# A change to a kernel

A Trainium2 kernel in raw Bass. Each change is traced through the code before it is run; then its result is given, and at the end why.

## The inputs

From the reference program:

~~~python
kernel_name = 'mk_flamingo_gated_d2_seqx_r8_06e8e5'
~~~

The reference program's inputs, by name, type and shape:

~~~text
x: float32 [32, 128, 128]
ctx_1024: float32 [32, 128, 128]
g_xattn: float32 [2]
g_ffn: float32 [2]
L0_xattn_Wq: float32 [128, 128]
L0_xattn_bq: float32 [128]
L0_xattn_Wk: float32 [128, 128]
L0_xattn_bk: float32 [128]
L0_xattn_Wv: float32 [128, 128]
L0_xattn_bv: float32 [128]
L0_xattn_Wo: float32 [128, 128]
L0_xattn_bo: float32 [128]
L0_ffn_Wg: float32 [128, 8]
L0_ffn_W1: float32 [8, 128, 256]
L0_ffn_W2: float32 [8, 256, 128]
L1_xattn_Wq: float32 [128, 128]
L1_xattn_Wkv: float32 [128, 256]
L1_ffn_gate_w: float32 [8, 128]
L1_ffn_w1: float32 [8, 128, 512]
L1_ffn_b1: float32 [8, 512]
L1_ffn_w2: float32 [8, 512, 128]
L1_ffn_b2: float32 [8, 128]
~~~

## The kernel

This version passes the check below. Parts that the changes do not touch are left out, as marked.

~~~python
from contextlib import ExitStack
import numpy as np
import concourse.bass as bass
from concourse import mybir
F32 = mybir.dt.float32
F16 = mybir.dt.float16
BF16 = mybir.dt.bfloat16
I32 = mybir.dt.int32
ALU = mybir.AluOpType
ACT = mybir.ActivationFunctionType
AX_X = mybir.AxisListType.X
P = 128
B = 32
D = 128
H = 16
HD = D // H
G = 4
J = 4
E = 8
T = B * P
PAIRS = B // 2
CAP = T // E
HID = (256, 512)
TILE = 256
TILES = (T // TILE + E - 1, 2 * T // TILE + E - 1)
BLOCKS = TILES[0] * (TILE // P)
REG = T + TILE
ROW = D + 4
PAD_ROW = 2 * T
LN_EPS = 1e-5
SHIFT = 16384.0
SCALE = (HD ** -0.5, D ** -0.5)
W1COLS = (HID[0], HID[1] + HID[1] // P)
WCOLS = (W1COLS[0] + HID[0], W1COLS[1] + HID[1] + D)
BITS = 2
CANDS = 2 ** BITS - 1
HIGH = 8
ROUNDS = 30 // BITS
LOW_BITS = BITS * (ROUNDS - HIGH)
GROUPS = ((0, 3), (3, 3), (6, 3), (9, 3), (12, 2), (14, 2))
NB = 6
# ... lines 42 to 98 left out
    return at, np.concatenate(cols, axis=1), rows, pads
def head(g, j):
    return 8 * (j // 2) + 2 * g + j % 2
class Chain:
    def __init__(self, engine, sem):
        self.engine, self.sem, self.before, self.n = engine, sem, 0, 0
    def mark(self, instruction):
        instruction.then_inc(self.sem, 1)
        self.n += 1
    def sync(self):
        self.engine.wait_ge(self.sem, self.before + self.n)
    def link(self, instruction):
        instruction.then_inc(self.sem, 1)
        self.n += 1
        self.engine.wait_ge(self.sem, self.before + self.n)
class Pair:
    def __init__(self, layer, quarter, r):
        self.r, self.u = r, r % 2
        self.n = quarter + (PAIRS // 4) * layer
        self.p = quarter * 4 + r
        self.g = self.n * 4 + r
        self.h = self.n * 2 + r // 2
        self.b = self.p * 2
class Group:
    def __init__(self, k):
        self.k, self.v = k, k % 2
        self.first, pairs = GROUPS[k]
        self.last = self.first + pairs - 1
        self.b, self.n = 2 * self.first, 2 * pairs
class Tile:
    def __init__(self, layer, i):
        self.i = i
        self.g = i + TILES[0] * layer
        self.u, self.t, self.f = self.g % 2, self.g % 3, self.g % 4
        self.banks = 1 + layer
        self.hb = TILES[0] * layer + i * self.banks
def program(nc, at, x_in, ctx_in, gates_in, wsq_in, wg_in, vec_in, w0_in, w1_in, const_in,
            rows_in, pads_in, out):
    normed = nc.dram_tensor("normed", [T, D], F32, kind="Internal").ap()
    xs = nc.dram_tensor("dispatched", [E * REG + E * TILE, ROW], F32, kind="Internal").ap()
    ys = [nc.dram_tensor(f"returned{k}", [rows, D], F32, kind="Internal").ap()
          for k, rows in enumerate((TILES[0] * TILE, PAD_ROW + T + 2 * E * TILE))]
    spread = nc.dram_tensor("spread", [2, 2, G, J, HD, 3, 2 * P], F16, kind="Internal").ap()
    with ExitStack() as ctx:
        ctx.enter_context(nc.allow_low_precision(reason="counts up to 32 are exact in bfloat16"))
        def sb(name, shape, dt=F32):
            return ctx.enter_context(nc.sbuf_tensor(name, shape, dt))
        X = sb("X", [P, T])
        N = sb("N", [P, B, ROW])
        QS_N2 = sb("QS_N2", [P, 8 * H * P], F16)
        N2 = QS_N2[:, 0:2 * B * D].bitcast(F32).rearrange("p (b d) -> p b d", b=B)
        CONST = sb("CONST", [P, const_in.shape[1]])
        GATES = sb("GATES", [P, 4])
        WSQ = sb("WSQ", [P, 7, D])
        WG = sb("WG", [P, 2, E])
        VEC = sb("VEC", [P, D + 3])
        LG = sb("LG", [P, B * E])
        BEFORE = sb("BEFORE", [P, P], BF16)
        ONES = sb("ONES", [P, P], BF16)
        SAME = sb("SAME", [P, P], BF16)
        ROWS = sb("ROWS", [P, 2 * B], I32)
        WALL = sb("WALL", [P, E * max(WCOLS)])
        CT = sb("CT", [P, 4, 2 * P])
        STATS = sb("STATS", [P, 2, 6])
        MV = sb("MV", [P, 2, 2, 2])
        EXPO = sb("EXPO", [P, 2])
        VE = sb("VE", [P, 2, 2])
        VE_N = sb("VE_N", [P, 2, 2])
        MINUS = sb("MINUS", [P, 2, 2])
        RSTD = sb("RSTD", [P, 2, 2])
        STATS_N = sb("STATS_N", [P, 2, 6])
        MV_N = sb("MV_N", [P, 2, 2, 2])
        RSTD_N = sb("RSTD_N", [P, 2, 2])
        OFFSET_N = sb("OFFSET_N", [P, 2, 2])
        BIAS = sb("BIAS", [P, D])
        XN = sb("XN", [P, 2, 2 * D])
        XT_HL_WR = sb("XT_HL_WR", [P, 3 * max(W1COLS)])
        XT = XT_HL_WR[:, 0:4 * D].rearrange("p (u n) -> p u n", u=2)
        HL = XT_HL_WR[:, 4 * D:12 * D].bitcast(F16).rearrange("p (u k n) -> p u k n", u=2, k=2)
        QS = QS_N2[:, 0:8 * H * P].rearrange("p (r h n) -> p r h n", r=4, h=H)
        KS = sb("KS", [P, 4, G, 2 * P], F16)
        VA = sb("VA", [P, 4, 2, H, 32])
        MX = sb("MX", [P, 2, 32])
        MH = sb("MH", [32, 2, 2, P], F16)
        PT = sb("PT", [P, 2, H, P])
        OT = sb("OT", [P, 4 * P])
        RC = sb("RC", [P, 2 * H])
        OK = sb("OK", [P, 2 * D])
        OKT = sb("OKT", [P, 2 * D])
        NT = sb("NT", [P, 2 * D])
        SHX = sb("SHX", [P, NB * E + NB])
        EXG = sb("EXG", [P, NB * E + NB])
        TOP = sb("TOP", [P, NB])
        SUMS = sb("SUMS", [P, NB])
        DEN = sb("DEN", [P, NB])
        M12 = sb("M12", [P, NB * E])
        CUM = sb("CUM", [P, NB * E])
        SH2 = sb("SH2", [P, NB * E])
        CHOICE = sb("CHOICE", [P, 2, NB * E])
        PLACED = sb("PLACED", [P, 2, NB * E])
        MASKG = sb("MASKG", [P, 2, 1 + NB, E], BF16)
        SHARE = sb("SHARE", [P, E], BF16)
        STARTF = sb("STARTF", [P, max(TILES)])
        PICK = sb("PICK", [P, 4, 2])
        PR = sb("PR", [P, B, E])
        RA = sb("RA", [P, E, B])
        RB = sb("RB", [P, E, B])
        RK = sb("RK", [P, E, B])
        RX = sb("RX", [P, 1 + E * B])
        W0 = sb("W0", [P, B])
        CUT = sb("CUT", [P, 2, B], I32)
        LIST = sb("LIST", [P, BLOCKS], I32)
        FIRST_IDS = sb("FIRST_IDS", [P, BLOCKS])
        MASK = sb("MASK", [P, E, B], BF16)
        SM = sb("SM", [P, 8, B])
        CN = sb("CN", [P, E], BF16)
        EX = sb("EX", [P, 8, E])
        PRT = PT[:, 0, 0:2, :].rearrange("p h q -> p (h q)")
        HITS = PT[:, 1, 0:2 * CANDS, :].rearrange("p h q -> p (h q)").rearrange("p (m n) -> p m n", m=CANDS)
        BITS_I = PT[:, 0, 2:4, :].rearrange("p h q -> p (h q)").bitcast(I32)
        LOW_I = PT[:, 0, 4:6, :].rearrange("p h q -> p (h q)").bitcast(I32)
        LOWS = PT[:, 0, 6:8, :].rearrange("p h q -> p (h q)")
        COUNT = sb("COUNT", [P, CANDS], BF16)
        CAND = sb("CAND", [P, CANDS])
        PRE = sb("PRE", [P, CANDS])
        PASSED = sb("PASSED", [P, CANDS])
        NPASS = sb("NPASS", [P, 1])
        FOUND = sb("FOUND", [P, 3], I32)
        THR = sb("THR", [P, E])
        SLOT = sb("SLOT", [P, 2, B], I32)
        NTM = max(TILES)
        TT = sb("TT", [P, 3, NTM, E])
        TV = sb("TV", [P, 4, NTM])
        TBL = sb("TBL", [P, 2, NTM], I32)
        CNTI = sb("CNTI", [P, E], I32)
        XG = PT[:, 0].rearrange("p h q -> p (h q)")[:, 0:6 * ROW].rearrange("p (u c w) -> p u c w", u=3, c=2)
        XGT = sb("XGT", [P, 2, TILE])
        META_ROW = sb("META_ROW", [P, 4, 2], I32)
        META_W = sb("META_W", [P, 4, 2])
        WR = XT_HL_WR[:, :].rearrange("p (u n) -> p u n", u=3)
        HT = sb("HT", [P, 2, HID[1] // P, TILE])
        YG = HT[:, :, :, :].rearrange("p u m n -> p (u m n)").rearrange("p (r c d) -> p r c d", r=8, c=2)
        POS = HT[:, :, :, :].rearrange("p u m n -> p (u m n)").bitcast(BF16).rearrange("p (b n) -> p b n", b=B)
        OWN = PT[:, 0, 8:16, :].rearrange("p h q -> p (h q)").bitcast(BF16)[:, 0:B * BLOCKS].rearrange("p (b n) -> p b n", b=B)
        IDS = PT[:, 1].rearrange("p h q -> p (h q)").bitcast(BF16)[:, 0:2 * B * BLOCKS].rearrange("p (b k n) -> p b k n", b=B, k=2)
        YS = PT[:, 1].rearrange("p h q -> p (h q)")[:, 0:8 * D].rearrange("p (u c d) -> p u c d", u=4, c=2)
        bank = [ctx.enter_context(nc.psum_tensor(f"bank{k}", [P, 512], F32)) for k in range(8)]
        ST, MB, PF, PG, PA, PO = bank[0:2], bank[2:4], bank[4], bank[5], bank[6], bank[7]
        (loaded, x_loaded, experts_loaded, cx0, cx1, x_stats, x_rstd, x_norm, front_t, front_kept, qk_done, hi_done, hl_done, v_done,
         v_kept, written0, written1, spread0, spread1, m_banks, m_read, m_t, m_split, shift0, shift1, s_banks, exp_done,
         av_done, av_kept, o_t, o_kept, ok_t, ok_kept, wo_done, x_new, x_bias, bias_done, n_stats, n_rstd, n_copied, n_t,
         n_kept, lg_done, lg_kept, dve_own, pool_own, act_own, set_dve, set_pool, shifted, exp_e, lows_cut, lows_ready, candidates, counted_act,
         mask_ready, own, ids_p, ids_b, positions, listed, list_ready, normed_kept, counted, ranked, tables_ready, scattered, pads, xg0, xg1, xg2, w_loaded, w_kept, meta,
         xg_t, xg_kept, h_done, gelu_done, y_done, y_kept, sc0, sc1, sc2, sc3, yl0, yl1, yl2, yl3, xa0, xa1, xa2, so0, so1, so2, so3, yg0, yg1, yg2, yg3, combined, stored,
         settled, g_shift, g_exp, g_mask, g_rank, g_read, g_sum, g_slot, g_weight) = (
            ctx.enter_context(nc.semaphore(n)) for n in """loaded x_loaded experts_loaded cx0 cx1 x_stats x_rstd x_norm front_t
            front_kept qk_done hi_done hl_done v_done v_kept written0 written1 spread0 spread1 m_banks m_read m_t m_split
            shift0 shift1 s_banks exp_done av_done av_kept o_t o_kept ok_t ok_kept wo_done x_new x_bias bias_done
            n_stats n_rstd n_copied n_t n_kept lg_done lg_kept dve_own pool_own act_own set_dve set_pool
            shifted exp_e lows_cut lows_ready candidates counted_act mask_ready own ids_p ids_b positions listed list_ready normed_kept counted ranked tables_ready scattered pads xg0 xg1 xg2 w_loaded w_kept
            meta xg_t xg_kept h_done gelu_done y_done y_kept sc0 sc1 sc2 sc3 yl0 yl1 yl2 yl3 xa0 xa1 xa2 so0 so1 so2 so3 yg0 yg1 yg2 yg3 combined stored settled
            g_shift g_exp g_mask g_rank g_read g_sum g_slot g_weight""".split())
        WRITTEN, SPREAD = (written0, written1), (spread0, spread1)
        SHF, CXS, XGS = (shift0, shift1), (cx0, cx1), (xg0, xg1, xg2)
        SC = (sc0, sc1, sc2, sc3)
        YL = (yl0, yl1, yl2, yl3)
        XA, SO, YGS = (xa0, xa1, xa2), (so0, so1, so2, so3), (yg0, yg1, yg2, yg3)
        def before(count):
            return max(count, 0) if isinstance(count, int) else count
        def settle(engine):
            engine.sem_inc(settled, 1)
        def const(name):
            a, b = at[name]
            return CONST[:, a:b]
        ident = const("ident")
        LOADS = 6
        FIRST = B // 4
        def pair_slots(layer, slot, entering=None):
            for p in range(-4, PAIRS + (3, 5)[layer]):
                if entering:
                    entering(p)
                slot(p, lambda d: Pair(layer, (p + d) // 4, (p + d) % 4) if 0 <= p + d < PAIRS else None)
        def group(layer, last):
            for k in range(len(GROUPS)):
                if layer == 1 and Group(k).last == last:
                    return Group(k)
        def tile_slots(layer, slot):
            n = TILES[layer]
            for i in range(-2, n + 1):
                slot(lambda d: Tile(layer, i + d) if 0 <= i + d < n else None)
        def await_rows(engine, a):
            if a.g < TILES[0]:
                engine.wait_ge(XA[a.t], 32 * (a.g // 3 + 1))
            else:
                engine.wait_ge(XGS[a.t], 16 * (a.g // 3 + 1 - len(range(a.t, TILES[0], 3))))
        def await_results(engine, a):
            turns, first = a.g // 4, len(range(a.f, TILES[0], 4))
            if turns > first:
                engine.wait_ge(SC[a.f], 32 * (turns - first))
            elif turns:
                engine.wait_ge(SO[a.f], 16 * turns)
        def batch(pair, c):
            return X[:, (pair.b + c) * D:(pair.b + c + 1) * D]
        def two(pair):
            return X[:, pair.b * D:(pair.b + 2) * D].rearrange("p (c d) -> p c d", c=2)
        block = ctx.enter_context(nc.Block())
        @block.sync
        def _(sp):
# ... lines 307 to 312 left out
            def padding(p):
                if p == 0:
                    sp.dma_start(xs[E * REG:, :], pads_in[E * TILE:, :]).then_inc(pads, 16)
            def matrices(p):
                if 2 <= p < 2 + E:
                    cols = slice((p - 2) * WCOLS[1], (p - 1) * WCOLS[1])
                    sp.dma_start(WALL[:, cols], w1_in[:, cols]).then_inc(w_loaded, 16)
            AHEAD = (PAIRS, PAIRS + 1)
            def context(n):
                sp.wait_ge(qk_done, before(n.g - 1) if n.g not in AHEAD else PAIRS)
                sp.wait_ge(v_done, before(n.g - 3))
                sp.dma_start(CT[:, n.r, :], ctx_in[:, n.b * P:(n.b + 2) * P]).then_inc(CXS[n.u], 16)
            def attention_slot(p, pair):
                if a := pair(0):
                    sp.wait_ge(m_split, a.g + 1)
# ... lines 328 to 344 left out
                    def write(part, queries, keys):
                        to = spread[f.u, 0, 0, 0, :, queries, :]
                        both = bass.AP(to.tensor, to.offset, [[row, P], [P * row + (keys - queries) * 2 * P, 2], [1, 2 * P]])
                        sp.dma_start(both, HL[:, f.u, part, :].rearrange("p (k n) -> p k n", k=2)).then_inc(WRITTEN[f.u], 16)
# ... lines 349 to 357 left out
            def first_experts():
                for i in range(TILES[0]):
                    a = Tile(0, i)
                    sp.wait_ge(y_kept, a.g + 1)
                    sp.dma_start(ys[0][i * TILE:(i + 1) * TILE, :].rearrange("(c p) d -> p c d", p=P), YS[:, a.f, :, :]).then_inc(SO[a.f], 16)
                for k in range(2):
                    context(Pair(1, 0, k))
            def second_experts():
                sp.wait_ge(tables_ready, 2)
                for e in range(E):
                    r = sp.value_load(CNTI[0:1, e:e + 1], min_val=0, max_val=T)
                    sp.dma_start(xs[bass.ds(r + e * REG, TILE), :],
                                 pads_in[e * TILE:(e + 1) * TILE, :]).then_inc(pads, 16)
                sp.wait_ge(pads, 16 * (1 + E))
                sp.wait_ge(scattered, 16 * B * 2)
                for i in range(TILES[1]):
                    a = Tile(1, i)
                    sp.wait_ge(xg_t, a.g - 2)
                    sp.wait_ge(meta, before(i - 2))
                    r = sp.value_load(TBL[0:1, 0, i:i + 1], min_val=0, max_val=E * REG + (E - 1) * TILE)
                    sp.dma_start(XG[:, a.t, :, :],
                                 xs[bass.ds(r, TILE), :].rearrange("(p c) w -> p c w", c=2)).then_inc(XGS[a.t], 16)
                for r in range(4):
                    sp.wait_ge(SC[r], 32 * len([g for g in range(TILES[0], TILES[0] + TILES[1]) if g % 4 == r]))
                for k in range(4):
                    b = slice(8 * k, 8 * k + 8)
                    y = ys[1].rearrange("(b p) d -> p b d", p=P)
                    sp.dma_start(N[:, b, 0:D], y[:, B + 8 * k:B + 8 * k + 8, :]).then_inc(YL[k], 16)
                    sp.dma_start(N2[:, b, 0:D], y[:, b, :]).then_inc(YL[k], 16)
# ... lines 387 to 390 left out
            for k in range(4):
                sp.wait_ge(combined, PAIRS + k + 1)
                sp.dma_start(out[8 * k:8 * k + 8].rearrange("b p d -> p b d"),
                             X[:, 8 * k * D:(8 * k + 8) * D].rearrange("p (b d) -> p b d", b=8)).then_inc(stored, 16)
            sp.wait_ge(stored, 64)
        @block.gpsimd
        def _(pool):
# ... lines 398 to 401 left out
            pool.wait_ge(set_pool, 2)
            for r in range(4):
                nc.gpsimd.memset(QS_N2[0:96, 2 * r * H * P:2 * (r + 1) * H * P].bitcast(F32), 0.0).then_inc(set_pool, 1)
                pool.wait_ge(set_pool, r + 3)
            pool.wait_ge(loaded, 16 * LOADS)
            def attention_slot(layer):
                def slot(p, pair):
                    n, a, z = pair(4), pair(0), pair(-2)
                    todo = stores(p) if layer == 1 else []
                    if layer == 1:
                        for ahead in (4, 5) if p == -4 else (5,):
                            if g := pair(ahead):
                                gather_results(g)
                    if layer == 1 and a and not group(1, p - 5):
                        for k, b in todo[0:1]:
                            dispatch(k, b)
                        todo = todo[1:]
                    if n:
                        pool.wait_ge(x_stats, n.g + 1)
                        pool.wait_ge(x_norm, before(n.g - 1))
                        chain.link(nc.gpsimd.tensor_scalar(out=VE[:, n.u, :], in0=MV[:, n.u, :, 1], scalar1=LN_EPS, scalar2=None, op0=ALU.add))
                        nc.gpsimd.tensor_tensor(out=RSTD[:, n.u, :], in0=VE[:, n.u, :], in1=EXPO[:, :], op=ALU.pow).then_inc(x_rstd, 1)
                    if n and layer == 0:
                        if n.p == 0:
                            pool.wait_ge(bias_done, 2)
                        pool.wait_ge(x_norm, n.g + 1)
                        nc.gpsimd.tensor_tensor(out=two(n), in0=two(n), in1=BIAS[:, :].unsqueeze(1).broadcast_to([P, 2, D]),
                                                op=ALU.add).then_inc(x_bias, 1)
                    if layer == 1 and a:
                        if d := group(1, p - 5):
                            pool.wait_ge(g_weight, d.k + 1)
                        for unit, (k, b) in zip((3, 4, 5, 6), todo):
                            pool.wait_ge(s_banks, 8 * a.g - 4 + unit + 1)
                            dispatch(k, b)
                    if layer == 1 and p == PAIRS + 1:
                        for k, b in todo[0:4]:
                            dispatch(k, b)
                        todo = todo[4:]
                    if z:
                        pool.wait_ge(n_stats, z.g + 1)
                        pool.wait_ge(n_copied, before(z.g - 1))
                        nc.gpsimd.tensor_scalar(out=MINUS[:, z.u, :], in0=MV_N[:, z.u, :, 0], scalar1=-1.0, scalar2=None, op0=ALU.mult)
                        chain.link(nc.gpsimd.tensor_scalar(out=VE_N[:, z.u, :], in0=MV_N[:, z.u, :, 1], scalar1=LN_EPS, scalar2=None, op0=ALU.add))
                        chain.link(nc.gpsimd.tensor_tensor(out=RSTD_N[:, z.u, :], in0=VE_N[:, z.u, :], in1=EXPO[:, :], op=ALU.pow))
                        nc.gpsimd.tensor_tensor(out=OFFSET_N[:, z.u, :], in0=MINUS[:, z.u, :], in1=RSTD_N[:, z.u, :],
                                                op=ALU.mult).then_inc(n_rstd, 1)
                    if not a:
                        if d := group(layer, p - 5):
                            pool.wait_ge(g_weight, d.k + 1)
                        for k, b in todo:
                            dispatch(k, b)
                return slot
            def gather_results(g):
                if g.p >= 8:
                    pool.wait_ge(combined, g.p - 7)
                for c in range(2):
                    pool.indirect_dma_start(YG[:, g.p % 8, c, :], None, ys[0][:, :],
                                            bass.IndirectOffsetOnAxis(ap=SLOT[:, 0, g.b + c:g.b + c + 1], axis=0)).then_inc(YGS[g.r], 16)
            def dispatch(k, b):
                pool.indirect_dma_start(xs[:, :], bass.IndirectOffsetOnAxis(ap=SLOT[:, k, b:b + 1], axis=0),
                                        N[:, b, :], None).then_inc(scattered, 16)
            def stores(p):
                todo = []
                for k in range(len(GROUPS)):
                    d = Group(k)
                    turn = p - d.last - 5
                    if turn in (0, 1, 2):
                        count = 2 * d.n
                        ends = (0, 2, 7, 12) if d.n == 6 else (0, count, count, count)
                        todo += [(i % 2, d.b + i // 2) for i in range(ends[turn], ends[turn + 1])]
                return todo
            def first_experts():
                pool.wait_ge(own, 1)
                nc.gpsimd.tensor_tensor(out=IDS[:, :, 1, :], in0=OWN[:, :, :], in1=const("batch").unsqueeze(2).broadcast_to([P, B, BLOCKS]),
                                        op=ALU.mult).then_inc(ids_b, 1)
                pool.wait_ge(normed_kept, 16 * PAIRS)
                pool.wait_ge(list_ready, 1)
                for i in range(TILES[0]):
                    a = Tile(0, i)
                    if a.g >= 3:
                        pool.wait_ge(xg_t, a.g - 2)
                    for c in range(2):
                        pool.indirect_dma_start(XG[:, a.t, c, 0:D], None, normed[:, :],
                                                bass.IndirectOffsetOnAxis(ap=LIST[:, 2 * i + c:2 * i + c + 1], axis=0)).then_inc(XA[a.t], 16)
                for r in range(4):
                    pool.wait_ge(SO[r], 16 * len(range(r, TILES[0], 4)))
            def second_experts():
                for i in range(TILES[1]):
                    a = Tile(1, i)
                    pool.wait_ge(y_kept, a.g + 1)
                    for c in range(2):
                        pool.indirect_dma_start(ys[1][:, :], bass.IndirectOffsetOnAxis(ap=META_ROW[:, a.f, c:c + 1], axis=0),
                                                YS[:, a.f, c, :], None).then_inc(SC[a.f], 16)
            pair_slots(0, attention_slot(0))
            first_experts()
            pair_slots(1, attention_slot(1))
            second_experts()
        @block.scalar
        def _(act):
# ... lines 501 to 508 left out
            def attention_slot(layer):
                def slot(p, pair):
                    r, f, a, b, z, y = pair(2), pair(3), pair(0), pair(-1), pair(-2), pair(-3)
                    def exponentials(x, i):
                        if x:
                            c, g = i // G, i % G
                            act.wait_ge(s_banks, 8 * x.g + i + 1)
                            if g == 0:
                                act.wait_ge(av_done, before(2 * x.g + c - 1))
                            nc.scalar.activation(PT[:, c, 4 * g:4 * g + 4, :].rearrange("p j q -> p (j q)"),
                                                 ST[i % 2][:, :], ACT.Exp, scale=SCALE[layer]).then_inc(exp_done, 1)
# ... lines 520 to 571 left out
            def values_of(a):
                blocks = VA[:, a.r, :, :, :].rearrange("p c h w -> p (c h w)").rearrange("p (k e w) -> p k e w", e=4, w=2 * HD)
                return blocks[:, :, 0:4:3, 0:HD]
            def expert_layer(layer):
# ... lines 576 to 588 left out
                def slot(tile):
                    if a := tile(1):
                        act.wait_ge(xg_t, a.g + 1)
                        act.wait_ge(h_done, before(Tile(layer, a.i - 2).hb + a.banks) if a.i >= 2 else a.hb - a.i * a.banks)
                        nc.scalar.activation(XGT[:, a.u, :], bank[4 + a.u][:, 0:TILE], ACT.Copy).then_inc(xg_kept, 1)
                    if a := tile(0):
                        act.wait_ge(y_done, before(a.g - 1))
                        if layer == 0:
                            act.wait_ge(h_done, a.hb + 1)
                            nc.scalar.activation(HT[:, a.u, 0:2, :].rearrange("p m n -> p (m n)"), bank[2 * a.u][:, :],
                                                 ACT.Gelu).then_inc(gelu_done, 1)
                        else:
                            for m in range(4):
                                if m % 2 == 0:
                                    act.wait_ge(h_done, a.hb + m // 2 + 1)
                                last = nc.scalar.activation(HT[:, a.u, m, :], bank[2 * a.u + m // 2][:, TILE * (m % 2):TILE * (m % 2) + TILE],
                                                            ACT.Gelu, bias=WR[:, a.t, HID[1] + m:HID[1] + m + 1])
                            last.then_inc(gelu_done, 1)
                tile_slots(layer, slot)
            for layer in range(2):
# ... lines 609 to 611 left out
        def _(pe):
# ... lines 613 to 616 left out
            def transpose(to, of, n=P):
                return nc.tensor.transpose(to, of, ident[0:n, 0:n])
            def attention_slot(layer):
                WQ, WK, WV = (WSQ[:, 4 * layer + k, :] for k in range(3))
                def slot(p, pair):
                    f, r, m, a, b, z, y = pair(3), pair(2), pair(1), pair(0), pair(-1), pair(-2), pair(-3)
                    def scores(x, i):
                        if x:
                            c, g = i // G, i % G
                            if i == 0:
                                pe.wait_ge(SHF[x.u], 32 * (x.h + 1))
                            pe.wait_ge(exp_done, before(8 * x.g + i - 1))
                            nc.tensor.matmul(ST[i % 2][:, :].rearrange("p (j q) -> p j q", j=J),
                                             KS[0:98, x.r, g, c * P:(c + 1) * P],
                                             QS[0:98, x.r, J * g:J * g + J, c * P:(c + 1) * P],
                                             start=True, stop=True).then_inc(s_banks, 1)
                    def scores_for_maxima(i):
                        if m:
                            c, g = i // G, i % G
                            if i == 0:
                                pe.wait_ge(SPREAD[m.u], 80 * (m.h + 1))
                            pe.wait_ge(m_read, before(8 * m.g + i - 1))
                            for j in range(J):
                                last = nc.tensor.matmul(MB[i % 2][:, j * P:(j + 1) * P],
                                                        QS[0:96, m.r, J * g + j, c * P:(c + 1) * P],
                                                        KS[0:96, m.r, g, c * P:(c + 1) * P], start=True, stop=True)
                            last.then_inc(m_banks, 1)
                    scores_for_maxima(0)
                    scores(b, 4)
                    if a:
                        pe.wait_ge(m_read, 8 * a.g + 8)
                        pe.wait_ge(hl_done, r.g + 1 if r else PAIRS * (layer + 1))
                        transpose(PG[0:32, 256:256 + P], MX[:, a.u, :]).then_inc(m_t, 1)
                    if f:
# ... lines 651 to 664 left out
                    if r:
                        pe.wait_ge(front_kept, f.g + 1 if f else r.g + 1)
                        pe.wait_ge(v_kept, r.g)
                        if y:
# ... lines 669 to 702 left out
                    if d := group(layer, p - 4):
                        pe.wait_ge(g_mask, d.k + 1)
                        pe.wait_ge(o_kept, z.g + 1 if z else 2 * PAIRS)
                        rank_group(d)
                    if z and layer == 0:
# ... lines 708 to 733 left out
                def rank_group(d):
                    n = d.n
                    to = PO[:, 0:n * E].rearrange("p (b e) -> p b e", e=E)
                    mask = MASKG[:, d.v, :, :]
                    nc.tensor.matmul(to, BEFORE[:, :], mask[:, 1:n + 1, :], start=True, stop=False)
                    nc.tensor.matmul(to, ONES[:, :], SHARE[:, :].unsqueeze(1).broadcast_to([P, n, E]), start=False, stop=False)
                    for k in range(n):
                        last = nc.tensor.matmul(to[:, k:, :], ONES[:, :],
                                                mask[:, k:k + 1, :].broadcast_to([P, n - k, E]), start=False, stop=(k == n - 1))
                    last.then_inc(g_rank, 1)
                def values(b, c):
                    pe.wait_ge(exp_done, 8 * b.g + 4 * c + 4)
                    if c == 0:
                        pe.wait_ge(v_kept, b.g + 1)
                        pe.wait_ge(av_kept, b.g)
                    for j in range(J):
                        for g in range(G):
                            last = nc.tensor.matmul(PA[32 * g:32 * g + 32, 256 * c + P * (j // 2):256 * c + P * (j // 2) + P],
                                                    VA[:, b.r, c, head(g, j), :], PT[:, c, J * g + j, :],
                                                    start=(j % 2 == 0), stop=(j % 2 == 1))
                    last.then_inc(av_done, 1)
                return slot
            def rank():
                nc.tensor.matmul(PF[:, 0:E * B], BEFORE[:, :], MASK[:, :, :].rearrange("p e b -> p (e b)"), start=True, stop=True)
                nc.tensor.matmul(PG[:, 0:E * B], ONES[:, :], MASK[:, :, :].rearrange("p e b -> p (e b)"), start=True,
                                 stop=True).then_inc(ranked, 1)
            def expert_layer(layer):
# ... lines 761 to 788 left out
                M = hid // P
                def slot(tile):
                    if a := tile(1):
                        await_rows(pe, a)
                        pe.wait_ge(xg_kept, before(a.g - 1))
                        for c in range(2):
                            last = transpose(bank[4 + a.u][:, c * P:(c + 1) * P], XG[:, a.t, c, 0:D])
                        last.then_inc(xg_t, 1)
                    if a := tile(0):
                        pe.wait_ge(xg_kept, a.g + 1)
                        pe.wait_ge(w_kept, a.g + 1)
                        pe.wait_ge(gelu_done, before(a.g - 1))
                        for m in range(M):
                            last = nc.tensor.matmul(bank[2 * a.u + m // 2][:, TILE * (m % 2):TILE * (m % 2) + TILE],
                                                    WR[:, a.t, m * P:(m + 1) * P], XGT[:, a.u, :], start=True, stop=True)
                            if m % 2:
                                last.then_inc(h_done, 1)
                    if a := tile(-1):
                        pe.wait_ge(gelu_done, a.g + 1)
                        pe.wait_ge(y_kept, before(a.g - 1))
                        r = pe.value_load(TBL[0:1, 1, a.i:a.i + 1], min_val=0, max_val=(E - 1) * WCOLS[layer])
                        for c in range(2):
                            for m in range(M):
                                last = nc.tensor.matmul(bank[6 + a.u][:, c * D:(c + 1) * D], HT[:, a.u, m, c * P:(c + 1) * P],
                                                        WALL[:, bass.ds(r + (W1COLS[layer] + m * D), D)], start=(m == 0), stop=(m == M - 1))
                        last.then_inc(y_done, 1)
                pe.wait_ge(tables_ready, layer + 1)
                tile_slots(layer, slot)
# ... lines 817 to 820 left out
        def _(dve):
            V = nc.vector
# ... lines 823 to 829 left out
            V.tensor_copy(BEFORE[:, :], const("before")).then_inc(set_dve, 1)
# ... lines 831 to 840 left out
            V.tensor_scalar(out=BIAS[:, :], in0=VEC[:, 0:D], scalar1=GATES[:, 0:1], scalar2=None,
                            op0=ALU.mult).then_inc(bias_done, 1)
            def stats(pair, tmp, mv):
                V.bn_stats(out=tmp[:, 0, :], in_=batch(pair, 0))
                link(V.bn_stats(out=tmp[:, 1, :], in_=batch(pair, 1)))
                V.bn_aggr(out=mv[:, 0, :], in_=tmp[:, 0, :])
                return V.bn_aggr(out=mv[:, 1, :], in_=tmp[:, 1, :])
            def choose(d, step):
# ... lines 849 to 855 left out
                if step == 0:
                    dve.wait_ge(lg_kept, PAIRS + d.last + 1)
                    mark(V.tensor_reduce(out=TOP[:, 0:n], in_=lg, op=ALU.max, axis=AX_X))
                if step == 1:
# ... lines 860 to 872 left out
                if step == 6:
                    V.tensor_reduce(out=SHX[:, w:w + n], in_=three(SH2), op=ALU.max, axis=AX_X).then_inc(g_shift, 1)
                if step == 7:
                    dve.wait_ge(g_shift, d.k + 1)
# ... lines 877 to 895 left out
                if step == 12:
                    dve.wait_ge(g_exp, d.k + 1)
                    dve.wait_ge(g_weight, d.k)
                    V.tensor_reduce(out=SUMS[:, 0:n], in_=three(EXG), op=ALU.add, axis=AX_X).then_inc(g_sum, 1)
                second = EXG[:, w:w + n]
                if step == 15:
# ... lines 902 to 909 left out
                if step == 19:
                    dve.wait_ge(g_slot, d.k + 1)
                    V.tensor_copy(N[:, d.b:d.b + n, D + 3], SLOT[:, 0, d.b:d.b + n]).then_inc(g_weight, 1)
                if step == 13:
                    dve.wait_ge(g_rank, d.k + 1)
                    V.tensor_tensor(out=PLACED[:, :, 0:w], in0=CHOICE[:, :, 0:w], in1=PO[:, 0:w].unsqueeze(1).broadcast_to([P, 2, w]),
                                    op=ALU.mult).then_inc(g_read, 1)
                if step == 14:
                    dve.wait_ge(g_read, d.k + 1)
                    V.tensor_reduce(out=SLOT[:, :, d.b:d.b + n], in_=PLACED[:, :, 0:w].rearrange("p k (b e) -> p k b e", e=E),
                                    op=ALU.add, axis=AX_X).then_inc(g_slot, 1)
            STEPS = ((0,), (1, 2), (3, 4), (5, 6), (7, 8, 9, 10), (11,), (13,), (14,))
            def attention_slot(layer):
                def slot(p, pair):
                    def routing(u):
                        if d := group(layer, p - 4):
                            for step in STEPS[u]:
                                choose(d, step)
                        if u == 4 and (d := group(layer, p - 5)):
                            for step in (12, 15, 16, 17, 18, 19):
                                choose(d, step)
                    m, a, b, z, f, n = pair(1), pair(0), pair(-1), pair(-2), pair(3), pair(4)
                    def maxima(i):
                        if m:
                            c, g = i // G, i % G
                            if i == 0:
                                dve.wait_ge(m_t, before(m.g - 1))
                            dve.wait_ge(m_banks, 8 * m.g + i + 1)
                            V.tensor_reduce(out=MX[:, m.u, 2 * J * g + c:2 * J * (g + 1):2],
                                            in_=MB[i % 2][:, :].rearrange("p (j k) -> p j k", j=J),
                                            op=ALU.max, axis=AX_X).then_inc(m_read, 1)
                    maxima(0)
                    if a:
                        dve.wait_ge(m_t, a.g + 1)
                        dve.wait_ge(SHF[a.u], 32 * a.h)
                        top = PG[0:32, 256:256 + P]
                        link(V.tensor_scalar(out=MH[:, a.u, 0, :], in0=top, scalar1=-1.0 / SHIFT, scalar2=None, op0=ALU.mult))
                        V.scalar_tensor_tensor(out=MH[:, a.u, 1, :], in0=top, scalar=-1.0 / SHIFT,
                                               in1=MH[:, a.u, 0, :], op0=ALU.mult, op1=ALU.subtract).then_inc(m_split, 1)
                    routing(0)
                    if n and layer == 1:
                        dve.wait_ge(YGS[n.r], 32 * (n.p // 4 + 1))
                        for c in range(2):
                            last = V.scalar_tensor_tensor(out=batch(n, c), in0=YG[:, n.p % 8, c, :], scalar=W0[:, n.b + c:n.b + c + 1],
                                                          in1=batch(n, c), op0=ALU.mult, op1=ALU.add)
                        last.then_inc(combined, 1)
                        dve.wait_ge(combined, n.p + 1)
                    maxima(1)
                    if n:
                        dve.wait_ge(x_norm, before(n.g - 1))
                        dve.wait_ge(x_stats, n.g)
# ... lines 961 to 1016 left out
            def over_b(x):
                return x.unsqueeze(2).broadcast_to([P, E, B])
            def over_e(x):
                return x.unsqueeze(1).broadcast_to([P, E, B])
            def by_row(x):
                return x.rearrange("p e b -> p b e")
            def tt(out, a, b, op):
                link(V.tensor_tensor(out=out, in0=a, in1=b, op=op))
            def ts(out, a, s1, op0, s2=None, op1=None):
                link(V.tensor_scalar(out=out, in0=a, scalar1=s1, scalar2=s2, op0=op0, **({"op1": op1} if op1 else {})))
            def reduce(out, a, op):
                link(V.tensor_reduce(out=out, in_=a, op=op, axis=AX_X))
# ... lines 1029 to 1033 left out
            def first_best(values, best):
                reduce(best, by_row(values), ALU.max)
                tt(rb, values, over_e(best), ALU.is_ge)
                tt(rb, rb, less, ALU.mult)
                reduce(sm[7], by_row(rb), ALU.min)
                V.tensor_tensor(out=mask, in0=less, in1=over_e(sm[7]), op=ALU.is_equal).then_inc(mask_ready, 1)
            def ranks(n):
                dve.wait_ge(ranked, n)
                link(V.tensor_tensor_scan(out=RX[:, 1:E * B], data0=PG[:, 0:E * B - 1], data1=const("segment")[:, 1:E * B],
                                          initial=0.0, op0=ALU.add, op1=ALU.mult))
                tt(rk.rearrange("p e b -> p (e b)"), RX[:, 0:E * B], PF[:, 0:E * B], ALU.add)
            def starts():
                steps = TT[:, 0, :, :].rearrange("p i e -> p (i e)")[:, 0:2 * E * E].rearrange("p (e k) -> p e k", e=E)
                tt(steps, ex[1].unsqueeze(2).broadcast_to([P, E, 2 * E]),
                   const("tile_steps").unsqueeze(1).broadcast_to([P, E, 2 * E]), ALU.is_gt)
                reduce(ex[2], steps, ALU.add)
                link(V.tensor_tensor_scan(out=ex[3], data0=const("segment8"), data1=ex[2], initial=0.0,
                                          op0=ALU.mult, op1=ALU.add))
                tt(ex[4], ex[3], ex[2], ALU.subtract)
# ... lines 1053 to 1057 left out
                def over_i(x):
                    return x.unsqueeze(1).broadcast_to([P, n, E])
# ... lines 1060 to 1086 left out
            def probabilities(layer):
                dve.wait_ge(lg_kept, PAIRS * (layer + 1))
                lg = LG[:, :].rearrange("p (b e) -> p b e", b=B)
                reduce(sm[0], lg, ALU.max)
                V.tensor_tensor(out=PR[:, :, :], in0=lg, in1=sm[0].unsqueeze(2).broadcast_to([P, B, E]),
                                op=ALU.subtract).then_inc(shifted, 1)
                dve.wait_ge(exp_e, layer + 1)
                reduce(sm[0], PR[:, :, :], ALU.add)
                link(V.reciprocal(sm[1], sm[0]))
                tt(PR[:, :, :], PR[:, :, :], sm[1].unsqueeze(2).broadcast_to([P, B, E]), ALU.mult)
            def route_by_experts():
# ... lines 1098 to 1138 left out
                tt(ra, pr, thr, ALU.is_gt)
                V.tensor_reduce(out=CN[:, :], in_=ra, op=ALU.add, axis=AX_X).then_inc(mask_ready, 1)
                ranks(1)
                ts(ex[0], PO[:, 0:E], -1.0, ALU.mult, float(CAP), ALU.add)
# ... lines 1143 to 1175 left out
            def expert_layer(layer):
                if layer == 0:
                    probabilities(layer)
                    dve.wait_ge(experts_loaded, 32)
                    dve.wait_ge(n_copied, PAIRS)
                    route_by_experts()
                    list_tokens()
# ... lines 1183 to 1190 left out
                def slot(tile):
                    if a := tile(2):
                        if a.i >= 3:
                            dve.wait_ge(gelu_done, a.g - 2)
                            dve.wait_ge(h_done, Tile(layer, a.i - 3).hb + a.banks)
                        r = dve.value_load(TBL[0:1, 1, a.i:a.i + 1], min_val=0, max_val=(E - 1) * W)
                        V.tensor_copy(WR[:, a.t, 0:W1COLS[layer]], WALL[:, bass.ds(r, W1COLS[layer])]).then_inc(w_kept, 1)
                    if (a := tile(1)) and layer == 1:
                        await_rows(dve, a)
                        await_results(dve, a)
                        dve.wait_ge(meta, a.i)
                        row = XG[:, a.t, :, :]
                        is_first, is_second, w1, w2 = (PICK[:, k, :] for k in range(4))
                        link(V.scalar_tensor_tensor(out=is_first, in0=row[:, :, D + 3], scalar=STARTF[:, a.i:a.i + 1],
                                                    in1=const("place"), op0=ALU.subtract, op1=ALU.is_equal))
                        V.tensor_tensor(out=w1, in0=is_first, in1=row[:, :, D + 1], op=ALU.mult)
                        link(V.tensor_scalar(out=is_second, in0=is_first, scalar1=-1.0, scalar2=1.0, op0=ALU.mult, op1=ALU.add))
                        V.scalar_tensor_tensor(out=META_ROW[:, a.f, :], in0=is_second, scalar=float(T), in1=row[:, :, D],
                                               op0=ALU.mult, op1=ALU.add)
                        link(V.tensor_tensor(out=w2, in0=is_second, in1=row[:, :, D + 2], op=ALU.mult))
                        V.tensor_tensor(out=META_W[:, a.f, :], in0=w1, in1=w2, op=ALU.add).then_inc(meta, 1)
                    if (a := tile(-1)) and layer == 0:
                        dve.wait_ge(y_done, a.g + 1)
                        await_results(dve, a)
                        V.tensor_copy(YS[:, a.f, :, :].rearrange("p c d -> p (c d)"), bank[6 + a.u][:, 0:2 * D]).then_inc(y_kept, 1)
                    if (a := tile(-1)) and layer == 1:
                        dve.wait_ge(y_done, a.g + 1)
                        dve.wait_ge(meta, a.i + 1)
                        y = bank[6 + a.u][:, 0:2 * D].rearrange("p (c d) -> p c d", c=2)
                        r = dve.value_load(TBL[0:1, 1, a.i:a.i + 1], min_val=0, max_val=(E - 1) * W)
                        link(V.tensor_tensor(out=YS[:, a.f, :, :], in0=y,
                                             in1=WALL[:, bass.ds(r + (W - D), D)].unsqueeze(1).broadcast_to([P, 2, D]), op=ALU.add))
                        for c in range(2):
                            last = V.tensor_scalar(out=YS[:, a.f, c, :], in0=YS[:, a.f, c, :], scalar1=META_W[:, a.f, c:c + 1],
                                                   scalar2=None, op0=ALU.mult)
                        last.then_inc(y_kept, 1)
                tile_slots(layer, slot)
            def combine(k):
                rows = slice(8 * k, 8 * k + 8)
                x = X[:, 8 * k * D:(8 * k + 8) * D].rearrange("p (b d) -> p b d", b=8)
                dve.wait_ge(YL[k], 32)
                link(V.tensor_tensor(out=N2[:, rows, 0:D], in0=N2[:, rows, 0:D], in1=N[:, rows, 0:D], op=ALU.add))
                V.scalar_tensor_tensor(out=x, in0=N2[:, rows, 0:D], scalar=GATES[:, 3:4], in1=x, op0=ALU.mult, op1=ALU.add).then_inc(combined, 1)
            def rest_of_x(p):
                if p == 0:
                    dve.wait_ge(x_loaded, 16)
# ... lines 1237 to 1242 left out
def kernel(x, ctx_1024, g_xattn, g_ffn, L0_xattn_Wq, L0_xattn_bq, L0_xattn_Wk, L0_xattn_bk, L0_xattn_Wv, L0_xattn_bv,
# ... lines 1244 to 1255 left out
    def first(w1):
        return np.transpose(np.asarray(w1), (1, 0, 2))
    def second(w2):
        e, hid, _ = w2.shape
        return np.transpose(np.asarray(w2).reshape(e, hid // P, P, D), (2, 0, 1, 3)).reshape(P, e, hid // P * D)
# ... lines 1261 to 1274 left out
    args = [nc.dram_tensor(f"in_{n}", a.shape, mybir.dt.from_np(a.dtype), kind="ExternalInput").ap() for n, a in arrays.items()]
    out = nc.dram_tensor("out", (B, P, D), F32, kind="ExternalOutput").ap()
# ... lines 1277 to 1280 left out
~~~

## The check

Each version is built for the chip and then run in the instruction-level simulator with its race detector on. The run must end, and the outputs must be finite and agree with the reference within bounds. A version can fail by a data race, a semaphore race, a deadlock, NaN or inf, wrong values, a read of memory that it has not written, or a refusal by the build. The simulator fills memory that was never written with NaN and refuses most reads of bytes that still belong to an earlier tile.

## Change 1, to the kernel above

~~~diff
--- before.py
+++ after.py
@@ -408,10 +408,6 @@
                 def slot(p, pair):
                     n, a, z = pair(4), pair(0), pair(-2)
                     todo = stores(p) if layer == 1 else []
-                    if layer == 1:
-                        for ahead in (4, 5) if p == -4 else (5,):
-                            if g := pair(ahead):
-                                gather_results(g)
                     if layer == 1 and a and not group(1, p - 5):
                         for k, b in todo[0:1]:
                             dispatch(k, b)
@@ -427,6 +423,9 @@
                         pool.wait_ge(x_norm, n.g + 1)
                         nc.gpsimd.tensor_tensor(out=two(n), in0=two(n), in1=BIAS[:, :].unsqueeze(1).broadcast_to([P, 2, D]),
                                                 op=ALU.add).then_inc(x_bias, 1)
+                    if layer == 1:
+                        for k in range(2 * p + 9, min(2 * p + 11, PAIRS)):
+                            gather_results(Pair(1, k // 4, k % 4))
                     if layer == 1 and a:
                         if d := group(1, p - 5):
                             pool.wait_ge(g_weight, d.k + 1)
@@ -485,6 +484,7 @@
                                                 bass.IndirectOffsetOnAxis(ap=LIST[:, 2 * i + c:2 * i + c + 1], axis=0)).then_inc(XA[a.t], 16)
                 for r in range(4):
                     pool.wait_ge(SO[r], 16 * len(range(r, TILES[0], 4)))
+                gather_results(Pair(1, 0, 0))
             def second_experts():
                 for i in range(TILES[1]):
                     a = Tile(1, i)
~~~

### Trace

1. The diff, hunk by hunk.
- Hunk 1 removes from the Pool slot the layer-1 gathers of `pair(5)` (and `pair(4)` at p = -4), at the top of the slot.
- Hunk 2 adds, after the `n` blocks, gathers of pairs 2p+9 and 2p+10 (below PAIRS = 16).
- Hunk 3 gathers pair 0 at the end of `first_experts`.
- Touched through `gather_results`: `YG[:, p % 8]`, `YGS[p % 4]`, `SLOT[:, 0]`, `ys[0]` and the wait on `combined`. No shape, pool or PSUM bank changes.

2. Which pairs are gathered, and when? Before: p = -4 gives 0 and 1, then p gives p+5. After: pair 0 early; p = -4: 1, 2; p = -3: 3, 4; p = -2: 5, 6; p = -1: 7, 8; p = 0: 9, 10; p = 1: 11, 12; p = 2: 13, 14; p = 3: `range(15, 16)` gives 15; p = 4: `range(17, 16)` is empty. For p = -4, 2p+9 = 1, so no negative index. Every pair is gathered once, in ascending order.

3. Does pair 0's gather read `ys[0]` early? It follows `pool.wait_ge(SO[r], 16 * len(range(r, TILES[0], 4)))` for all four r, so every store has landed. `YG` aliases `HT`; those stores followed `y_kept`, which followed `y_done`, the last use of `HT`. The old gather stood directly after the same waits, as `stores(-4)` is empty. Closed by the SO loop.

4. Can the new place deadlock? Vector at slot p combines n = p+4 after `dve.wait_ge(YGS[n.r], 32 * (n.p // 4 + 1))`. Pool at p = -4 waits `x_stats` for pair 0, which needs pair 0's gather: issued already. It then gathers 1 and 2, needed at slots -3 and -2. Pair 3 is issued at -3 and needed at -1; pair 15 is issued at 3 and needed at 11. The `combined` waits: pair 8 at p = -1 needs 1; pair 10 at 0 needs 3; pair 14 at 2 needs 7, which is pair 6, vector's n in slot 2; pair 15 at 3 needs 8, pair 7, n in slot 3. Pool has by then waited `x_stats` of that same n, so these close. No cycle.

5. Is a `YG` slot overwritten before its read? Pair k reuses the slot of k-8, and `combined >= k-7` counts pair k-8's reading. Pair 8 needs combined 1. Closed by `pool.wait_ge(combined, g.p - 7)`.

6. The semaphores are a ring of four, the buffers a ring of eight. Can increments of pair k meet a wait meant for pair k-4?
- Before: at p, pair p+5 shares its semaphore with p+1; Pool had passed `x_stats` of pair p+3 in the previous slot, so vector's wait for p+1 was behind it.
- After, p = -2: pair 6 shares `YGS[2]` with pair 2; Pool has just waited `x_stats` of n = 2, which vector reaches after pair 2's wait. Safe.
- p = -1: n = 3. Pair 7 shares with pair 3, consumed. Pair 8 shares `YGS[0]` with pair 4, whose wait is `YGS[0] >= 64` in vector's slot 0.

7. Does anything Pool has waited on at p = -1 imply that pair 4's gathers landed? Its waits on vector are `x_stats` n.g+1 for pair 3, `x_norm` for an earlier count, and `combined >= 1`. `a` and `z` are both None. Vector's waits up to pair 3 cover YGS[0] to 32, and YGS[1], YGS[2] and YGS[3] to 32; none covers pair 4. Pair 4 was issued in slot -3 and may still be in flight.

8. So pair 4's two DMAs (+16 each, 32 to 64) and pair 8's two (64 to 96) are in flight together on `YGS[0]`. The Trainium skill's DMA page states that engines finish independently, that an intermediate count does not tell which bytes landed, and that two DMAs in flight on one semaphore can pass a wait early. Shared issue on the Pool queue gives no order. `YGS[0] >= 64` can be met by a mixture of increments.

9. Does it recur? At p = 0, n = 4; pair 9 shares with 5 and pair 10 with 6, waited for in slots 1 and 2. Pool knows only `combined >= 3` and `x_stats` of pair 4. At p = 1, pair 11 shares with 7, and n = 5. The same hole repeats up to pair 15 at p = 3, which shares with pair 11 while n = 7.

10. Other places: `SLOT` entries are rewritten for layer 1 by step 14, in slot last+4, long after these gathers; W0 is untouched. The lines left out of the slots cannot add a Pool wait between the printed gathers, since the Pool slot is printed whole. The data consequence, reading unlanded `YG` rows, follows from the same hole and is schedule-dependent. The unordered semaphore increments exist on every schedule, so a semaphore race is forecast first, at `YGS[0]` with pairs 4 and 8.

Verdict before the run: it fails with a semaphore race (chance of passing: 6 in 100).

### Result

The version failed with a semaphore race.

~~~text
SemaphoreRace: DVE (I-13511) waits for semaphore $195 yg0 >= 64, which can be met by Pool (I-2017) (incremented it to 48), Pool (I-2020) (incremented it to 64) and also by Pool (I-2052) (incremented it to 80), Pool (I-2055) (incremented it to 96): on hardware the wait may pass after either.
~~~

## Trying a fix

Steps 6 to 8 found this fault. Vector's wait `yg0 >= 64` is meant for pair 4, counted by I-2017 (48) and I-2020 (64), but pair 8's I-2052 (80) and I-2055 (96) can be in flight too. Each of the eight `YG` slots gets its own semaphore.

~~~diff
--- before.py
+++ after.py
@@ -251,5 +251,5 @@
          mask_ready, own, ids_p, ids_b, positions, listed, list_ready, normed_kept, counted, ranked, tables_ready, scattered, pads, xg0, xg1, xg2, w_loaded, w_kept, meta,
          xg_t, xg_kept, h_done, gelu_done, y_done, y_kept, sc0, sc1, sc2, sc3, yl0, yl1, yl2, yl3, xa0, xa1, xa2, so0, so1, so2, so3, yg0, yg1, yg2, yg3, combined, stored,
-         settled, g_shift, g_exp, g_mask, g_rank, g_read, g_sum, g_slot, g_weight) = (
+         settled, g_shift, g_exp, g_mask, g_rank, g_read, g_sum, g_slot, g_weight, yg4, yg5, yg6, yg7) = (
             ctx.enter_context(nc.semaphore(n)) for n in """loaded x_loaded experts_loaded cx0 cx1 x_stats x_rstd x_norm front_t
             front_kept qk_done hi_done hl_done v_done v_kept written0 written1 spread0 spread1 m_banks m_read m_t m_split
@@ -258,10 +258,10 @@
             shifted exp_e lows_cut lows_ready candidates counted_act mask_ready own ids_p ids_b positions listed list_ready normed_kept counted ranked tables_ready scattered pads xg0 xg1 xg2 w_loaded w_kept
             meta xg_t xg_kept h_done gelu_done y_done y_kept sc0 sc1 sc2 sc3 yl0 yl1 yl2 yl3 xa0 xa1 xa2 so0 so1 so2 so3 yg0 yg1 yg2 yg3 combined stored settled
-            g_shift g_exp g_mask g_rank g_read g_sum g_slot g_weight""".split())
+            g_shift g_exp g_mask g_rank g_read g_sum g_slot g_weight yg4 yg5 yg6 yg7""".split())
         WRITTEN, SPREAD = (written0, written1), (spread0, spread1)
         SHF, CXS, XGS = (shift0, shift1), (cx0, cx1), (xg0, xg1, xg2)
         SC = (sc0, sc1, sc2, sc3)
         YL = (yl0, yl1, yl2, yl3)
-        XA, SO, YGS = (xa0, xa1, xa2), (so0, so1, so2, so3), (yg0, yg1, yg2, yg3)
+        XA, SO, YGS = (xa0, xa1, xa2), (so0, so1, so2, so3), (yg0, yg1, yg2, yg3, yg4, yg5, yg6, yg7)
         def before(count):
             return max(count, 0) if isinstance(count, int) else count
@@ -456,5 +456,5 @@
                 for c in range(2):
                     pool.indirect_dma_start(YG[:, g.p % 8, c, :], None, ys[0][:, :],
-                                            bass.IndirectOffsetOnAxis(ap=SLOT[:, 0, g.b + c:g.b + c + 1], axis=0)).then_inc(YGS[g.r], 16)
+                                            bass.IndirectOffsetOnAxis(ap=SLOT[:, 0, g.b + c:g.b + c + 1], axis=0)).then_inc(YGS[g.p % 8], 16)
             def dispatch(k, b):
                 pool.indirect_dma_start(xs[:, :], bass.IndirectOffsetOnAxis(ap=SLOT[:, k, b:b + 1], axis=0),
@@ -949,5 +949,5 @@
                     routing(0)
                     if n and layer == 1:
-                        dve.wait_ge(YGS[n.r], 32 * (n.p // 4 + 1))
+                        dve.wait_ge(YGS[n.p % 8], 32 * (n.p // 8 + 1))
                         for c in range(2):
                             last = V.scalar_tensor_tensor(out=batch(n, c), in0=YG[:, n.p % 8, c, :], scalar=W0[:, n.b + c:n.b + c + 1],
~~~

Pair k and pair k-8 now share a semaphore, and `combined >= k-7` puts the later increments after vector's wait for the earlier pair. The counts are 32 for pairs 0 to 7 and 64 for 8 to 15. No wait is added, so no new deadlock arises. The list grows from 110 to 114 semaphores; with yg0 at 195 the numbers should stay below 256. What remains is a left-out use of `YGS` or a hidden second fault, both unlikely. Chance of passing: 91 in 100.

The patched version passed the check.

The pass confirms that semaphores indexed by `g.p % 8` remove the reported race and that no further fault shows in the check; the patched version was not run on a chip. It cures the fault: pair 8 no longer increments the semaphore on which Vector waits for pair 4. All three hunks of change 1 remain and no wait is added; the price is four more semaphores. No other printed place needs mending.

## Why change 1 failed

For DMA increments such as these, one that a wait did not count is safe only when it is ordered after that wait, or after the increments that the wait counted. The message shows increments ordered after neither, and the Trainium skill's DMA page warns of two DMAs in flight on one semaphore. Before the change, Pool's wait for `x_stats` of a later pair gave this order. On a chip Vector could read unlanded `YG` rows (not run).

The trace in hindsight. Step 7 decided it, and the message bears out step 8. The result answers the question that step 6 raised about four semaphores under a ring of eight buffers. It names the first case only; the repeats listed in step 9 follow from the code but are not in the message, and the patched version closes them by the same indexing. Steps 4, 6 and 7 use the point where Vector raises `x_stats`, which is left out, although the printed order puts the gather wait before that part of the slot.

To carry over. When DMA gathers are issued further ahead, check the semaphore ring separately from the buffer ring: before a semaphore is reused, its new increments must be ordered after the consumer's earlier wait on it, or after the increments that this wait counted.
